# A change to a kernel

A Trainium2 kernel in Tile for eight cores. Each change is traced through the code before it is run; then its result is given, and at the end why.

## The inputs

From the reference program:

~~~python
kernel_name = 'mk_adj_resnorm_d2_adj_r2_6a0649'
~~~

The reference program's inputs, by name, type and shape, before any split over the cores:

~~~text
x: bfloat16 [2048, 256]
adj: bfloat16 [2048, 2048]
L1_gnn_W_sa: bfloat16 [256, 256]
L1_gnn_a_sa: bfloat16 [1, 512]
L1_gnn_W_gcnb: bfloat16 [256, 256]
L1_gnn_b_gcnb: bfloat16 [256]
L1_gnn_Wa: bfloat16 [1, 512]
L1_gnn_ba: bfloat16 [1]
L1_gnn_Wb: bfloat16 [1, 512]
L1_gnn_bb: bfloat16 [1]
~~~

## The kernel

This version passes the check below.

~~~python
from concourse import bass, mybir
from concourse.libnrt import PhysicalAddress, get_dma_mask_from_physical, logical_to_physical_core_id
F32 = mybir.dt.float32
BF16 = mybir.dt.bfloat16
ALU = mybir.AluOpType
ACT = mybir.ActivationFunctionType
ENG = mybir.EngineType
PSUM = bass.MemoryType.PSUM
GROUPS = [list(range(8))]
D = 256
PIECES = ((0, 0, 64), (0, 64, 128), (1, 0, 64), (1, 64, 128))
def input_shard_spec():
    return {"adj": (("core_a", "core_b", "hbm"), None)}
def kernel(tc, ins, outs):
    nc = tc.nc
    x, adj = ins["x"], ins["adj"]
    W_sa, a_sa = ins["L1_gnn_W_sa"], ins["L1_gnn_a_sa"]
    W_g, b_g = ins["L1_gnn_W_gcnb"], ins["L1_gnn_b_gcnb"]
    Wa, ba, Wb, bb = ins["L1_gnn_Wa"], ins["L1_gnn_ba"], ins["L1_gnn_Wb"], ins["L1_gnn_bb"]
    out = outs[0]
    V, S, G, T = nc.vector, nc.scalar, nc.gpsimd, nc.tensor
    AX = mybir.AxisListType.X
    with tc.tile_pool(name="c", bufs=1) as cp, tc.tile_pool(name="w", bufs=2) as wp, tc.tile_pool(
        name="ps", bufs=1, space=PSUM
    ) as pp, tc.manual_schedule(engines={ENG.PE, ENG.DVE, ENG.Activation, ENG.SP, ENG.Pool}):
        a0c = [cp.tile([128, 512], BF16, name=f"a0c{c}") for c in range(4)]
        a1h = [cp.tile([128, 1024], BF16, name=f"a1h{c}") for c in range(2)]
        a_nat = [[a[:] for a in a0c], [a1h[c // 2][:, (c % 2) * 512 : (c % 2 + 1) * 512] for c in range(4)]]
        m_nat = [[cp.tile([128, 512], BF16, name=f"m_nat{t}{c}") for c in range(4)] for t in range(2)]
        x_sb = [cp.tile([128, n, 257], BF16, name=f"x_sb{c}") for c, n in enumerate((4, 4, 4, 2, 2))]
        x_loc = cp.tile([128, 2, D], BF16, name="x_loc")
        wsa = cp.tile([128, 2, D], BF16, name="wsa")
        wsaT = cp.tile([128, 2, D], BF16, name="wsaT")
        wg = cp.tile([128, 2, 258], BF16, name="wg")
        wr2 = cp.tile([128, 2, 2], BF16, name="wr2")
        bg_row = cp.tile([1, 258], BF16, name="bg_row")
        a_col = cp.tile([128, 4], BF16, name="a_col")
        ones_m = cp.tile([128, 128], BF16, name="ones_m")
        ident = cp.tile([128, 128], BF16, name="ident")
        eps = cp.tile([128, 2], F32, name="eps")
        NH = cp.tile([128, 1], F32, name="NH")
        warm = cp.tile([128, 512], BF16, name="warm")
        dummy = cp.tile([128, 1], F32, name="dummy")
        at = cp.tile([128, 16, 256], BF16, name="at")
        nt = cp.tile([128, 16, 256], BF16, name="nt")
        edge = cp.tile([128, 16, 256], BF16, name="edge")
        eraw = cp.tile([128, 16, 256], BF16, name="eraw")
        sl_sb = cp.tile([128, 256], F32, name="sl_sb")
        et = cp.tile([128, 16, 256], BF16, name="et")
        x1p = [cp.tile([128, 258], BF16, name=f"x1p{t}") for t in range(2)]
        x1a = [cp.tile([128, 8, 128], BF16, name=f"x1a{t}") for t in range(2)]
        x1b = [cp.tile([128, 8, 130], BF16, name=f"x1b{t}") for t in range(2)]
        x1t = cp.tile([128, 2, 256], BF16, name="x1t")
        sr = [x1b[t][:, :, 128:130].bitcast(F32) for t in range(2)]
        msr = [cp.tile([128, 8, 1], F32, name=f"msr{t}") for t in range(2)]
        th = cp.tile([128, 2, 2], F32, name="th")
        sg = cp.tile([128, 2, 2], F32, name="sg")
        rat = cp.tile([128, 2], F32, name="rat")
        mul = cp.tile([128, 2], F32, name="mul")
        sgb = cp.tile([128, 2], F32, name="sgb")
        isg = cp.tile([128, 2], F32, name="isg")
        den = cp.tile([128, 2], F32, name="den")
        ca = cp.tile([128, 2], F32, name="ca")
        wl = cp.tile([128, 2], BF16, name="wl")
        pe = cp.tile([128, 2], F32, name="pe")
        uA = cp.tile([128, 2, 256], BF16, name="uA")
        dj = cp.tile([128, 2], F32, name="dj")
        hp = [cp.tile([128, 258], BF16, name=f"hp{t}") for t in range(2)]
        hg = [cp.tile([128, 8, 258], BF16, name=f"hg{t}") for t in range(2)]
        o_loc = [cp.tile([128, D], BF16, name=f"o_loc{t}") for t in range(2)]
        og = [cp.tile([128, 8, D], BF16, name=f"og{t}") for t in range(2)]
        V.memset(warm[:], 0.0)
        for c in range(5):
            V.memset(x_sb[c][:, :, 256:257], 1.0)
        V.memset(eps[:], 1e-5)
        V.memset(NH[:], -0.5)
        for t in range(2):
            V.memset(hp[t][:, 256:258], 1.0)
        V.memset(og[1][:], 0.0)
        xv = x.rearrange("(j p) d -> p j d", p=128)
        def load_a0(eng, c):
            eng.dma_start(a_nat[0][c], adj[0:128, c * 512 : (c + 1) * 512])
        def load_a1(eng, c):
            eng.dma_start(a1h[c][:], adj[128:256, c * 1024 : (c + 1) * 1024])
        def load_x(eng, c):
            lo, n = 4 * c if c < 4 else 14, x_sb[c].shape[1]
            eng.dma_start(x_sb[c][:, :, 0:256], xv[:, lo : lo + n, :])
        load_a0(nc.sync, 0)
        load_a0(S, 2)
        load_a0(nc.sync, 1)
        load_a0(S, 3)
        S.preload_act_table_set("natural_log_exp_and_others")
        load_a1(nc.sync, 0)
        load_a1(nc.sync, 1)
        load_x(nc.sync, 0)
        load_x(nc.sync, 1)
        load_x(nc.sync, 2)
        load_x(nc.sync, 3)
        load_x(nc.sync, 4)
        pid = nc.sync.partition_id()
        nc.sync.dma_start(x_loc[:], x[bass.ds(pid * 256, 256), :].rearrange("(t p) d -> p t d", t=2))
        nc.sync.dma_start(wsa[:], W_sa.rearrange("(k p) d -> p k d", p=128))
        G.memset(ident[:], 1.0)
        G.affine_select(
            out=ident[:], in_=ident[:], pattern=[[1, 128]], compare_op=ALU.is_equal, fill=0.0, base=0,
            channel_multiplier=-1,
        )
        G.memset(ones_m[:], 1.0)
        G.memset(og[0][:], 0.0)
        coll = tc.collective(
            replica_groups=GROUPS,
            shared_outs=[x1a[0][:], x1b[0][:], x1a[1][:], x1b[1][:], hg[0][:], hg[1][:], og[0][:], og[1][:]], sems=10,
        )
        cc = coll.__enter__()
        with nc.allow_non_contiguous_dma(reason="tiny"):
            nc.sync.dma_start(a_col[:], a_sa.rearrange("o (b p) -> (o p) b", p=128))
            for n, W in ((0, Wa), (1, Wb)):
                wv = W.rearrange("o (h k p) -> (o p) h k", p=128, k=2)
                nc.sync.dma_start(wg[:, :, 256 + n], wv[:, 0, :])
                nc.sync.dma_start(wr2[:, :, n], wv[:, 1, :])
            nc.sync.dma_start(bg_row[:, 0:256], b_g.rearrange("(o n) -> o n", o=1))
            nc.sync.dma_start(wg[:, :, 0:256], W_g.rearrange("(k p) d -> p k d", p=128))
            nc.sync.dma_start(bg_row[:, 256:257], ba.rearrange("(o n) -> o n", o=1))
            nc.sync.dma_start(bg_row[:, 257:258], bb.rearrange("(o n) -> o n", o=1))
        def bank(name, n, dt=F32):
            return pp.tile([128, 512], dt, name=name, tag=f"b{n}")
        def warmup(n, w):
            for _ in range(n):
                T.matmul(w, warm[:, 0:128], warm[:, 0 : w.shape[-1]], start=True, stop=True, skip_group_check=True)
        trs, trs_at = {}, {}
        def a_tr(t, g, n, eng=S):
            tr = bank(f"tr{t}{g}", n)
            trs[t, g] = tr
            for q in range(4):
                T.matmul(
                    tr[:, q * 128 : (q + 1) * 128], a_nat[t][g][:, q * 128 : (q + 1) * 128], ident[:],
                    start=(q == 0), stop=(q == 3), skip_group_check=True,
                )
            js, sl = slice(4 * g, 4 * g + 4), slice(t * 128, (t + 1) * 128)
            trs_at[t, g] = lambda e: (e.copy if e is S else e.tensor_copy)(
                at[:, js, sl], tr[:].rearrange("p (q i) -> p q i", q=4)
            )
            if eng is not None:
                trs_at[t, g](eng)
        def m_tr(t, g, eng):
            tr = trs[t, g]
            for q in range(4):
                T.matmul(
                    tr[:, q * 128 : (q + 1) * 128], m_nat[t][g][:, q * 128 : (q + 1) * 128], dg[t][:],
                    start=False, stop=(q == 3), skip_group_check=True,
                )
            if eng is not None:
                nt_evac(t, g, eng)
        def nt_evac(t, g, eng):
            js, sl = slice(4 * g, 4 * g + 4), slice(t * 128, (t + 1) * 128)
            (S.copy if eng is S else V.tensor_copy)(nt[:, js, sl], trs[t, g][:].rearrange("p (q i) -> p q i", q=4))
        def mm1(t, g, qs=range(4)):
            for q in qs:
                j = 4 * g + q
                T.matmul(
                    acc[t][:, 0:257], nt[:, j, t * 128 : (t + 1) * 128],
                    x_sb[g][:, q, :] if j < 14 else x_sb[4][:, j - 14, :],
                    start=(g == (0, 2)[t] and q == 0), stop=(g == (3, 1)[t] and q == 3),
                )
        srl = [x1p[t][:, 256:258].bitcast(F32) for t in range(2)]
        r_rep = cp.tile([128, 128], BF16, name="r_rep")
        cn = [cp.tile([128, 4], F32, name=f"cn{t}") for t in range(2)]
        dg = [cp.tile([128, 128], BF16, name=f"dg{t}") for t in range(2)]
        rr = [cp.tile([128, 1], F32, name=f"rr{t}") for t in range(2)]
        def count(t, c):
            V.tensor_scalar(
                out=m_nat[t][c][:], in0=a_nat[t][c], scalar1=0.0, scalar2=0.0, op0=ALU.is_gt, op1=ALU.add,
                accum_out=cn[t][:, c : c + 1],
            )
        def ratio(t):
            cj = wp.tile([128, 4], F32, name="cj")
            cm = wp.tile([128, 1], F32, name="cm")
            V.tensor_scalar(
                out=cj[:], in0=cn[t][:], scalar1=2.5e-25, scalar2=0.0, op0=ALU.max, op1=ALU.add, accum_out=cm[:]
            )
            G.tensor_tensor(out=rr[t][:], in0=cm[:], in1=NH[:], op=ALU.pow)
        def diag(t):
            V.tensor_scalar(out=dg[t][:], in0=ident[:], scalar1=rr[t][:], scalar2=None, op0=ALU.mult)
        def big(t, g, eng=V):
            js, sl = slice(4 * g, 4 * g + 4), slice(t * 128, (t + 1) * 128)
            if eng is V:
                eng.tensor_scalar(
                    out=edge[:, js, sl], in0=at[:, js, sl], scalar1=0.0, scalar2=None, op0=ALU.not_equal
                )
            else:
                eng.tensor_scalar(
                    out=edge[:, js, sl], in0=at[:, js, sl], scalar1=0.0, scalar2=0.0, op0=ALU.is_equal,
                    op1=ALU.is_equal,
                )
        def ln1(t, fill=()):
            w = wp.tile([128, D], F32, name="w")
            deg = acc[t][:, 256:257]
            V.scalar_tensor_tensor(
                out=w[:], in0=x_loc[:, t, :], scalar=deg, in1=acc[t][:, 0:256], op0=ALU.mult, op1=ALU.add
            )
            e2 = wp.tile([128, 1], F32, name="e2")
            V.tensor_scalar(out=e2[:], in0=deg, scalar1=deg, scalar2=1e-5, op0=ALU.mult, op1=ALU.mult)
            st = wp.tile([128, 6], F32, name="st")
            mv = wp.tile([128, 2], F32, name="mv")
            V.bn_stats(out=st[:], in_=w[:])
            V.bn_aggr(out=mv[:], in_=st[:])
            for f in fill:
                f()
            lv = wp.tile([128, 1], F32, name="lv")
            rs = wp.tile([128, 1], F32, name="rs")
            S.activation(lv[:], mv[:, 1:2], ACT.Ln, bias=e2[:])
            S.activation(rs[:], lv[:], ACT.Exp, scale=-0.5)
            def dot():
                d = wp.tile([128, 1], F32, name="dot")
                junk = wp.tile([128, D], F32, name="junk")
                V.scalar_tensor_tensor(
                    out=junk[:], in0=w[:], scalar=mv[:, 0:1], in1=mi[:, 0:256], op0=ALU.subtract, op1=ALU.mult,
                    accum_out=d[:],
                )
                return d
            if t == 1:
                d = dot()
            for lo, hi in ((0, 128), (128, 256)):
                V.tensor_scalar(
                    out=x1p[t][:, lo:hi], in0=w[:, lo:hi], scalar1=mv[:, 0:1], scalar2=rs[:],
                    op0=ALU.subtract, op1=ALU.mult,
                )
            if t == 0:
                d = dot()
            V.tensor_scalar(out=srl[t], in0=d[:], scalar1=rs[:], scalar2=None, op0=ALU.mult)
        incs = {}
        def send(s, dst, src):
            incs[s] = incs.get(s, 0) + cc.remote_dma_broadcast_einops(
                dst, src, remote_sem=cc.sems[s], repeat="R p f -> S p R f"
            )
        def left_a(t):
            sl = slice(t * 128, (t + 1) * 128)
            tx = bank("tx", 5 if t == 0 else 4, BF16)
            for k in range(2):
                T.transpose(tx[:, k * 128 : (k + 1) * 128], x1p[t][:, k * 128 : (k + 1) * 128], ident[:])
            (S.copy if t == 0 else V.tensor_copy)(x1t[:, :, sl], tx[:, 0:256].rearrange("p (k i) -> p k i", k=2))
        def left_b(t):
            for k in range(2):
                T.matmul(
                    sl_ps[:, t * 128 : (t + 1) * 128], wl[:, k : k + 1].to_broadcast([128, 128]), x1t[:, k, t * 128 : (t + 1) * 128],
                    start=(k == 0), stop=(k == 1), skip_group_check=True,
                )
        def left_c(t):
            S.copy(sl_sb[:, t * 128 : (t + 1) * 128], sl_ps[:, t * 128 : (t + 1) * 128])
        wps = bank("wps", 0)
        warmup(4, wps[:])
        warmup(1, wps[:, 0:128])
        for g in (0, 2, 1, 3):
            a_tr(0, g, 1 + g)
            count(0, g)
        ratio(0)
        count(1, 0)
        diag(0)
        a_tr(1, 0, 6)
        a_tr(1, 1, 5, eng=None)
        count(1, 1)
        count(1, 2)
        count(1, 3)
        ratio(1)
        m_tr(0, 0, S)
        m_tr(0, 2, S)
        m_tr(0, 1, V)
        m_tr(0, 3, None)
        a_tr(1, 2, 7)
        a_tr(1, 3, 0, eng=None)
        nt_evac(0, 3, S)
        trs_at[1, 3](S)
        mt = [cp.tile([128, 4, 128], BF16, name=f"mt{g}") for g in range(2)]
        hi = slice(128, 256)
        def positive(g):
            V.tensor_scalar(out=mt[g][:], in0=at[:, 4 * g : 4 * g + 4, hi], scalar1=0.0, scalar2=None, op0=ALU.is_gt)
        def scaled(eng, g):
            eng.tensor_tensor(
                out=mt[g][:], in0=mt[g][:], in1=r_rep[:].rearrange("p (o i) -> p o i", o=1).to_broadcast([128, 4, 128]),
                op=ALU.mult,
            )
        def summed(eng, g):
            eng.tensor_tensor(
                out=nt[:, 4 * g : 4 * g + 4, hi], in0=mt[g][:], in1=at[:, 4 * g : 4 * g + 4, hi], op=ALU.add
            )
        positive(0)
        diag(1)
        trs_at[1, 1](V)
        positive(1)
        acc = [bank("acc0", 1), None]
        mm1(0, 0)
        mm1(0, 1)
        rp = bank("rp", 2)
        T.matmul(rp[:, 0:128], ones_m[:], dg[1][:], start=True, stop=True)
        S.copy(r_rep[:], rp[:, 0:128])
        scaled(G, 1)
        summed(G, 1)
        scaled(V, 0)
        big(0, 2)
        m_tr(1, 2, S)
        mm1(0, 2)
        mm1(0, 3)
        m_tr(1, 3, S)
        acc[1] = bank("acc1", 6)
        mm1(1, 2, (0, 1))
        wtp = bank("wtp", 2, BF16)
        for b in range(2):
            for k in range(2):
                T.transpose(
                    wtp[:, (2 * b + k) * 128 : (2 * b + k + 1) * 128], wsa[:, k, b * 128 : (b + 1) * 128], ident[:]
                )
        S.copy(wsaT[:], wtp[:].rearrange("p (b d) -> p b d", b=2))
        mm1(1, 2, (2, 3))
        mm1(1, 3)
        mi = bank("mi", 3)
        for b in range(2):
            T.matmul(
                mi[:, 0:256], a_col[:, 2 + b : 3 + b].to_broadcast([128, 128]), wsaT[:, b, :], start=(b == 0),
                stop=(b == 1),
            )
        ln1(0, fill=(lambda: summed(V, 0), lambda: big(0, 1), lambda: big(0, 3)))
        mm1(1, 0)
        mm1(1, 1)
        send(0, x1a[0][:], x1p[0][:, 0:128])
        send(1, x1b[0][:].bitcast(F32), x1p[0][:, 128:258].bitcast(F32))
        big(0, 0, G)
        def decay(t):
            S.activation(dj[:, t : t + 1], srl[t], ACT.Exp, scale=-0.01)
            S.activation(hp[t][:, 256:257], srl[t], ACT.Exp, scale=-0.01)
        phs = [None, None]
        def project(t):
            ph = phs[t] = bank("ph", 2)
            for k in range(2):
                T.matmul(
                    ph[:, 0:256], x1t[:, k, t * 128 : (t + 1) * 128], wsa[:, k, :], start=(k == 0), stop=(k == 1)
                )
        def share(t):
            S.activation(hp[t][:, 0:256], phs[t][:, 0:256], ACT.Copy, scale=dj[:, t : t + 1])
        left_a(0)
        wlp = bank("wlp", 4)
        for k in range(2):
            for b in range(2):
                T.matmul(
                    wlp[:, k : k + 1], wsaT[:, b, k * 128 : (k + 1) * 128], a_col[:, b : b + 1],
                    start=(k == 0 and b == 0), stop=(b == 1), skip_group_check=True,
                )
        S.copy(wl[:], wlp[:, 0:2])
        decay(0)
        xmean = wp.tile([128, 1], F32, name="xmean")
        xj = wp.tile([128, D], BF16, name="xj")
        S.activation(xj[:], x1p[0][:, 0:256], ACT.Copy, scale=-1.0 / D, accum_out=xmean[:])
        fbs = [bank("fb0", 1), bank("fb1", 7)]
        for t in range(2):
            T.matmul(fbs[t][:, 0:258], ones_m[0:1, :], bg_row[:], start=True, stop=False, skip_group_check=True)
        project(0)
        sl_ps = bank("sl_ps", 5)
        left_b(0)
        UA = bank("UA", 0)
        def xs(t, r, k):
            return x1a[t][:, r, :] if k == 0 else x1b[t][:, r, 0:128]
        def mma(t, k):
            for r in range(8):
                T.matmul(
                    UA[:, k * 256 : (k + 1) * 256], xs(t, r, k), at[:, 2 * r + t, :],
                    start=(t == 0 and r == 0 and k == 0), stop=(t == 1 and r == 7), skip_group_check=True,
                )
        opened = set()
        def mme(t, h, rs, stop=False):
            for r in rs:
                T.matmul(
                    UE[h][:, 0:257], et[:, 2 * r + t, h * 128 : (h + 1) * 128], hg[t][:, r, 0:257],
                    start=h not in opened, stop=stop and r == rs[-1], skip_group_check=True,
                )
                opened.add(h)
        def escale(t):
            G.tensor_scalar(out=msr[t][:], in0=sr[t], scalar1=-0.99, scalar2=None, op0=ALU.mult)
        def eexp(t, r, lo=0, hi=256):
            j = 2 * r + t
            S.activation(eraw[:, j, lo:hi], sl_sb[:, lo:hi], ACT.Exp, bias=msr[t][:, r, :], scale=-0.99)
        def emin(t, r, n=1, lo=0, hi=256):
            js = slice(2 * r + t, 2 * (r + n - 1) + t + 1, 2)
            V.tensor_tensor(out=et[:, js, lo:hi], in0=eraw[:, js, lo:hi], in1=edge[:, js, lo:hi], op=ALU.min)
        scs = {}
        def esum(t, r):
            sc = scs[t, r] = wp.tile([128, 2, 256], F32, name="sc2", bufs=4)
            for q in range(2):
                V.tensor_scalar(
                    out=sc[:, q, :], in0=sl_sb[:], scalar1=sr[t][:, r + q, :], scalar2=0.0, op0=ALU.add, op1=ALU.max
                )
        def esum_pool(t, r, n, lo, hi):
            sc = scs[t, r] = wp.tile([128, n, hi - lo], F32, name="sc4", bufs=1)
            G.tensor_tensor(
                out=sc[:], in0=sl_sb[:, lo:hi].rearrange("p (o i) -> p o i", o=1).to_broadcast([128, n, hi - lo]),
                in1=sr[t][:, r : r + n, :].to_broadcast([128, n, hi - lo]), op=ALU.add,
            )
        def eexp2(t, r, n=2, lo=0, hi=256):
            js = slice(2 * r + t, 2 * (r + n - 1) + t + 1, 2)
            S.activation(eraw[:, js, lo:hi], scs[t, r][:], ACT.Exp, scale=-0.99)
        def emul(t, r):
            js = slice(2 * r + t, 2 * r + t + 3, 2)
            G.tensor_tensor(out=et[:, js, :], in0=eraw[:, js, :], in1=edge[:, js, :], op=ALU.mult)
        for i, ap in ((0, x1a[0]), (1, x1b[0])):
            cc.wait_inc(cc.sems[i], incs[i], acquire=[ap[:]])
        def mma_k(t, k, rs):
            for r in rs:
                T.matmul(
                    UA[:, k * 256 : (k + 1) * 256], xs(t, r, k), at[:, 2 * r + t, :],
                    start=(t == 0 and r == 0 and k == 0), stop=(t == 1 and r == 7), skip_group_check=True,
                )
        mma_k(0, 0, range(0, 8))
        escale(0)
        ln1(1)
        left_c(0)
        share(0)
        for r in range(4):
            eexp(0, r, 0, 128)
        send(3, x1a[1][:], x1p[1][:, 0:128])
        send(4, x1b[1][:].bitcast(F32), x1p[1][:, 128:258].bitcast(F32))
        send(2, hg[0][:], hp[0][:])
        mma_k(0, 1, range(0, 3))
        big(1, 0)
        big(1, 1)
        left_a(1)
        mma_k(0, 1, range(3, 7))
        big(1, 2)
        big(1, 3)
        left_b(1)
        left_c(1)
        decay(1)
        project(1)
        for i, ap in ((3, x1a[1]), (4, x1b[1]), (2, hg[0])):
            cc.wait_inc(cc.sems[i], incs[i], acquire=[ap[:]])
        mma_k(0, 1, range(7, 8))
        slc = bank("slc", 3)
        for t in range(2):
            for k in range(2):
                T.matmul(
                    slc[:, t : t + 1], x1t[:, k, t * 128 : (t + 1) * 128], wl[:, k : k + 1],
                    start=(t == 0 and k == 0), stop=(k == 1), skip_group_check=True,
                )
        for t in range(2):
            for k in range(2):
                T.matmul(
                    fbs[t][:, 256:258], x1t[:, k, t * 128 : (t + 1) * 128], wr2[:, k, :], start=False, stop=False,
                    skip_group_check=True,
                )
        mma(1, 0)
        mma(1, 1)
        UE = [bank("UE0", 6), bank("UE1", 4)]
        esum_pool(0, 0, 4, 128, 256)
        share(1)
        send(5, hg[1][:], hp[1][:])
        cc.wait_inc(cc.sems[5], incs[5], acquire=[hg[1][:]])
        escale(1)
        esum(0, 4)
        emin(0, 0, 4, 0, 128)
        eexp2(0, 4)
        emul(0, 4)
        esum(0, 6)
        eexp2(0, 0, 4, 128, 256)
        eexp2(0, 6)
        emul(0, 6)
        esum(1, 4)
        emin(0, 0, 4, 128, 256)
        esum(1, 6)
        eexp(1, 0)
        eexp(1, 1)
        eexp2(1, 4)
        emul(1, 4)
        V.tensor_copy(uA[:], UA[:].rearrange("p (k i) -> p k i", k=2))
        eexp2(1, 6)
        esum(1, 2)
        S.activation(pe[:], slc[:, 0:2], ACT.Exp, scale=0.01)
        eexp2(1, 2)
        emin(1, 0, 2)
        emin(1, 6, 2)
        V.tensor_scalar(out=pe[:], in0=pe[:], scalar1=1e-5, scalar2=None, op0=ALU.mult)
        mme(0, 0, (0, 1, 2, 3, 4, 5))
        mme(0, 1, (0, 1, 2, 3))
        for t in range(2):
            sl = slice(t * 128, (t + 1) * 128)
            for k in range(2):
                T.matmul(
                    fbs[t][:, 0:258], uA[:, k, sl], wg[:, k, :], start=False, stop=(k == 1), skip_group_check=True
                )
        mme(0, 0, (6, 7))
        mme(1, 0, (0, 1))
        for t in range(2):
            S.activation(th[:, t, :], fbs[t][:, 256:258], ACT.Exp, scale=-1.0)
        fc = [wp.tile([128, D], F32, name=f"fc{t}") for t in range(2)]
        S.copy(fc[0][:], fbs[0][:, 0:256])
        S.activation(dummy[:], eps[:, 0:1], ACT.Tanh)
        S.copy(fc[1][:], fbs[1][:, 0:256])
        emin(1, 2, 2)
        V.tensor_scalar(out=sg[:], in0=th[:], scalar1=1e15, scalar2=1.0, op0=ALU.min, op1=ALU.add)
        V.reciprocal(sgb[:], sg[:, :, 1])
        V.tensor_scalar(out=isg[:], in0=sg[:, :, 0], scalar1=2.0, scalar2=None, op0=ALU.mult)
        V.tensor_tensor(out=rat[:], in0=sg[:, :, 0], in1=sgb[:], op=ALU.mult)
        mme(1, 0, (6, 7, 4, 5, 2, 3), stop=True)
        mme(0, 1, (4, 5, 6, 7))
        mme(1, 1, (0, 1, 6, 7, 4, 5, 2, 3), stop=True)
        y2s = [None, None]
        rss = [wp.tile([128, 1], F32, name=f"rs2{t}") for t in range(2)]
        tsum, ysum, nmean = [wp.tile([128, 1], F32, name=n) for n in ("tsum", "ysum", "nmean")]
        def weight(t):
            for dst, k in ((mul, rat), (den, isg)):
                V.scalar_tensor_tensor(
                    out=dst[:, t : t + 1], in0=UE[t][:, 256:257], scalar=pe[:, t : t + 1], in1=k[:, t : t + 1],
                    op0=ALU.add, op1=ALU.mult,
                )
        def mix(t):
            t2 = wp.tile([128, D], F32, name="t2")
            V.scalar_tensor_tensor(
                out=t2[:], in0=fc[t][:], scalar=mul[:, t : t + 1], in1=UE[t][:, 0:256], op0=ALU.mult, op1=ALU.add
            )
            y2s[t] = t2
        def gate(t):
            V.reciprocal(ca[:, t : t + 1], den[:, t : t + 1])
            t3 = wp.tile([128, D], F32, name="t3")
            if t == 0:
                S.activation(t3[:], y2s[t][:], ACT.Tanh, scale=ca[:, t : t + 1], accum_out=tsum[:])
                G.tensor_scalar(
                    out=nmean[:], in0=tsum[:], scalar1=-0.5 / D, scalar2=xmean[:], op0=ALU.mult, op1=ALU.add
                )
            else:
                S.activation(t3[:], y2s[t][:], ACT.Tanh, scale=ca[:, t : t + 1])
            y2s[t] = t3
        def residual(t):
            y2 = wp.tile([128, D], F32, name="y2")
            V.scalar_tensor_tensor(
                out=y2[:], in0=y2s[t][:], scalar=0.5, in1=x1p[t][:, 0:256], op0=ALU.mult, op1=ALU.add
            )
            y2s[t] = y2
        def moments0():
            sq = wp.tile([128, D], F32, name="sq")
            S.activation(sq[:], y2s[0][:], ACT.Square, bias=nmean[:], accum_out=ysum[:])
            weight(1)
            mix(1)
            gate(1)
            S.activation(dummy[:], eps[:, 0:1], ACT.Sqrt)
            v = wp.tile([128, 1], F32, name="v2")
            V.tensor_scalar(out=v[:], in0=ysum[:], scalar1=1.0 / D, scalar2=1e-5, op0=ALU.mult, op1=ALU.add)
            G.tensor_tensor(out=rss[0][:], in0=v[:], in1=NH[:], op=ALU.pow)
        def finish0():
            V.tensor_scalar(
                out=o_loc[0][:], in0=y2s[0][:], scalar1=nmean[:], scalar2=rss[0][:], op0=ALU.add, op1=ALU.mult
            )
        def tail1():
            st = wp.tile([128, 6], F32, name="st2")
            mv = wp.tile([128, 2], F32, name="mv2")
            V.bn_stats(out=st[:], in_=y2s[1][:])
            V.bn_aggr(out=mv[:], in_=st[:])
            sd = wp.tile([128, 1], F32, name="sd2")
            S.activation(sd[:], mv[:, 1:2], ACT.Sqrt, bias=eps[:, 0:1])
            V.reciprocal(rss[1][:], sd[:])
            V.tensor_scalar(
                out=o_loc[1][:], in0=y2s[1][:], scalar1=mv[:, 0:1], scalar2=rss[1][:], op0=ALU.subtract, op1=ALU.mult
            )
        weight(0)
        mix(0)
        gate(0)
        residual(0)
        moments0()
        residual(1)
        finish0()
        tail1()
        ov = out.rearrange("(r t p) d -> t p r d", p=128, t=2)
        nc.sync.dma_start(ov[0][:, 0], o_loc[0][:])
        S.dma_start(ov[1][:, 0], o_loc[1][:])
        for arm in tc.SwitchCoreId([ENG.Pool]):
            me = arm.logical % 8
            dst = logical_to_physical_core_id(arm.logical - me, arm.node_id_4, trn_type="TRN2")
            pa = PhysicalAddress.from_phys(dst, node_id=arm.node_id_4)
            mask = get_dma_mask_from_physical(arm.pa.phys % 128, dst)
            if me != 0:
                for i, (t, lo, hi) in enumerate(PIECES):
                    cc.remote_dma(
                        og[t][lo:hi, me, :], o_loc[t][lo:hi, :], remote_sem=cc.sems[6 + i], pid=pa.pnc,
                        routing_id=pa.rid, dma_engine_mask=mask,
                    )
            if me == 0:
                total = 0
                for r in range(1, 8):
                    src = logical_to_physical_core_id(arm.logical - me + r, arm.node_id_4, trn_type="TRN2")
                    total += bin(get_dma_mask_from_physical(src, dst)).count("1")
                for i, (t, lo, hi) in enumerate(PIECES):
                    cc.wait_inc(cc.sems[6 + i], total, acquire=[og[t][lo:hi]])
        coll.__exit__(None, None, None)
        for t, lo, hi in PIECES:
            nc.sync.dma_start(ov[t][lo:hi, 1:8], og[t][lo:hi, 1:8])
~~~

## The check

Each version is built for the chip and then run in the instruction-level simulator with its race detector on. The run must end, and the outputs must be finite and agree with the reference within bounds. A version can fail by a data race, a semaphore race, a deadlock, NaN or inf, wrong values, a read of memory that it has not written, or a refusal by the build. The simulator fills memory that was never written with NaN and refuses most reads of bytes that still belong to an earlier tile. Tile gives a tile its slot at its first write; tiles of one tag take their slots in the order in which the code first writes them, while other ready work may be reordered; a deadlock over slots is found when the kernel is built.

## Change 1, to the kernel above

~~~diff
--- before.py
+++ after.py
@@ -374,31 +374,22 @@
                 opened.add(h)
         def escale(t):
             G.tensor_scalar(out=msr[t][:], in0=sr[t], scalar1=-0.99, scalar2=None, op0=ALU.mult)
-        def eexp(t, r, lo=0, hi=256):
-            j = 2 * r + t
-            S.activation(eraw[:, j, lo:hi], sl_sb[:, lo:hi], ACT.Exp, bias=msr[t][:, r, :], scale=-0.99)
-        def emin(t, r, n=1, lo=0, hi=256):
-            js = slice(2 * r + t, 2 * (r + n - 1) + t + 1, 2)
-            V.tensor_tensor(out=et[:, js, lo:hi], in0=eraw[:, js, lo:hi], in1=edge[:, js, lo:hi], op=ALU.min)
+        def eexp(t, r, h):
+            j, sl = 2 * r + t, slice(h * 128, (h + 1) * 128)
+            S.activation(eraw[:, j, sl], sl_sb[:, sl], ACT.Exp, bias=msr[t][:, r, :], scale=-0.99)
+        def four(ap, t, r, h):
+            return ap[:, 2 * r + t : 2 * r + t + 7 : 2, h * 128 : (h + 1) * 128]
         scs = {}
-        def esum(t, r):
-            sc = scs[t, r] = wp.tile([128, 2, 256], F32, name="sc2", bufs=4)
-            for q in range(2):
-                V.tensor_scalar(
-                    out=sc[:, q, :], in0=sl_sb[:], scalar1=sr[t][:, r + q, :], scalar2=0.0, op0=ALU.add, op1=ALU.max
-                )
-        def esum_pool(t, r, n, lo, hi):
-            sc = scs[t, r] = wp.tile([128, n, hi - lo], F32, name="sc4", bufs=1)
-            G.tensor_tensor(
-                out=sc[:], in0=sl_sb[:, lo:hi].rearrange("p (o i) -> p o i", o=1).to_broadcast([128, n, hi - lo]),
-                in1=sr[t][:, r : r + n, :].to_broadcast([128, n, hi - lo]), op=ALU.add,
-            )
-        def eexp2(t, r, n=2, lo=0, hi=256):
-            js = slice(2 * r + t, 2 * (r + n - 1) + t + 1, 2)
-            S.activation(eraw[:, js, lo:hi], scs[t, r][:], ACT.Exp, scale=-0.99)
-        def emul(t, r):
-            js = slice(2 * r + t, 2 * r + t + 3, 2)
-            G.tensor_tensor(out=et[:, js, :], in0=eraw[:, js, :], in1=edge[:, js, :], op=ALU.mult)
+        def esum(eng, t, r, h):
+            sc = scs[t, r, h] = wp.tile([128, 4, 128], F32, name=f"sc{t}{r}{h}", bufs=1)
+            eng.tensor_tensor(
+                out=sc[:], in0=sl_sb[:, h * 128 : (h + 1) * 128].rearrange("p (o i) -> p o i", o=1).to_broadcast([128, 4, 128]),
+                in1=sr[t][:, r : r + 4, :].to_broadcast([128, 4, 128]), op=ALU.add,
+            )
+        def eexp4(t, r, h):
+            S.activation(four(eraw, t, r, h), scs[t, r, h][:], ACT.Exp, scale=-0.99)
+        def emin(eng, t, r, h):
+            eng.tensor_tensor(out=four(et, t, r, h), in0=four(eraw, t, r, h), in1=four(edge, t, r, h), op=ALU.min)
         for i, ap in ((0, x1a[0]), (1, x1b[0])):
             cc.wait_inc(cc.sems[i], incs[i], acquire=[ap[:]])
         def mma_k(t, k, rs):
@@ -413,7 +404,7 @@
         left_c(0)
         share(0)
         for r in range(4):
-            eexp(0, r, 0, 128)
+            eexp(0, r, 0)
         send(3, x1a[1][:], x1p[1][:, 0:128])
         send(4, x1b[1][:].bitcast(F32), x1p[1][:, 128:258].bitcast(F32))
         send(2, hg[0][:], hp[0][:])
@@ -422,8 +413,9 @@
         big(1, 1)
         left_a(1)
         mma_k(0, 1, range(3, 7))
+        esum(V, 0, 4, 0)
         big(1, 2)
-        big(1, 3)
+        emin(V, 0, 0, 0)
         left_b(1)
         left_c(1)
         decay(1)
@@ -447,58 +439,53 @@
         mma(1, 0)
         mma(1, 1)
         UE = [bank("UE0", 6), bank("UE1", 4)]
-        esum_pool(0, 0, 4, 128, 256)
+        esum(G, 0, 0, 1)
         share(1)
         send(5, hg[1][:], hp[1][:])
         cc.wait_inc(cc.sems[5], incs[5], acquire=[hg[1][:]])
-        escale(1)
-        esum(0, 4)
-        emin(0, 0, 4, 0, 128)
-        eexp2(0, 4)
-        emul(0, 4)
-        esum(0, 6)
-        eexp2(0, 0, 4, 128, 256)
-        eexp2(0, 6)
-        emul(0, 6)
-        esum(1, 4)
-        emin(0, 0, 4, 128, 256)
-        esum(1, 6)
-        eexp(1, 0)
-        eexp(1, 1)
-        eexp2(1, 4)
-        emul(1, 4)
+        eexp4(0, 4, 0)
+        esum(V, 0, 4, 1)
+        esum(G, 1, 0, 1)
+        esum(G, 1, 4, 1)
+        esum(V, 1, 0, 0)
+        eexp4(0, 4, 1)
+        emin(V, 0, 4, 0)
+        esum(V, 1, 4, 0)
+        eexp4(1, 0, 0)
         V.tensor_copy(uA[:], UA[:].rearrange("p (k i) -> p k i", k=2))
-        eexp2(1, 6)
-        esum(1, 2)
+        eexp4(0, 0, 1)
+        emin(G, 0, 0, 1)
+        emin(V, 1, 0, 0)
+        eexp4(1, 4, 0)
+        emin(V, 1, 4, 0)
+        big(1, 3)
+        emin(G, 0, 4, 1)
         S.activation(pe[:], slc[:, 0:2], ACT.Exp, scale=0.01)
-        eexp2(1, 2)
-        emin(1, 0, 2)
-        emin(1, 6, 2)
+        eexp4(1, 0, 1)
+        emin(V, 1, 0, 1)
         V.tensor_scalar(out=pe[:], in0=pe[:], scalar1=1e-5, scalar2=None, op0=ALU.mult)
-        mme(0, 0, (0, 1, 2, 3, 4, 5))
-        mme(0, 1, (0, 1, 2, 3))
+        eexp4(1, 4, 1)
+        mme(0, 0, range(0, 8))
         for t in range(2):
             sl = slice(t * 128, (t + 1) * 128)
             for k in range(2):
                 T.matmul(
                     fbs[t][:, 0:258], uA[:, k, sl], wg[:, k, :], start=False, stop=(k == 1), skip_group_check=True
                 )
-        mme(0, 0, (6, 7))
-        mme(1, 0, (0, 1))
+        mme(1, 0, range(0, 8), stop=True)
         for t in range(2):
             S.activation(th[:, t, :], fbs[t][:, 256:258], ACT.Exp, scale=-1.0)
         fc = [wp.tile([128, D], F32, name=f"fc{t}") for t in range(2)]
         S.copy(fc[0][:], fbs[0][:, 0:256])
         S.activation(dummy[:], eps[:, 0:1], ACT.Tanh)
-        S.copy(fc[1][:], fbs[1][:, 0:256])
-        emin(1, 2, 2)
         V.tensor_scalar(out=sg[:], in0=th[:], scalar1=1e15, scalar2=1.0, op0=ALU.min, op1=ALU.add)
+        emin(V, 1, 4, 1)
         V.reciprocal(sgb[:], sg[:, :, 1])
         V.tensor_scalar(out=isg[:], in0=sg[:, :, 0], scalar1=2.0, scalar2=None, op0=ALU.mult)
         V.tensor_tensor(out=rat[:], in0=sg[:, :, 0], in1=sgb[:], op=ALU.mult)
-        mme(1, 0, (6, 7, 4, 5, 2, 3), stop=True)
-        mme(0, 1, (4, 5, 6, 7))
-        mme(1, 1, (0, 1, 6, 7, 4, 5, 2, 3), stop=True)
+        mme(0, 1, range(0, 4))
+        mme(1, 1, range(0, 8))
+        mme(0, 1, range(4, 8), stop=True)
         y2s = [None, None]
         rss = [wp.tile([128, 1], F32, name=f"rs2{t}") for t in range(2)]
         tsum, ysum, nmean = [wp.tile([128, 1], F32, name=n) for n in ("tsum", "ysum", "nmean")]
@@ -559,6 +546,7 @@
         weight(0)
         mix(0)
         gate(0)
+        S.copy(fc[1][:], fbs[1][:, 0:256])
         residual(0)
         moments0()
         residual(1)
~~~

### Trace

1. Hunks in order.
- Hunk 1, helpers: `eexp(t, r, h)` takes a half. `four` slices 16-row tiles at step 2. `esum(eng, t, r, h)` writes a [128, 4, 128] F32 tile, tag `sc{t}{r}{h}`, bufs=1. `eexp4` writes `eraw` and `emin(eng, ...)` writes `et`. Gone: the clamp `op1=ALU.max`, `emul`, `esum_pool`, tags sc2 and sc4.
- Hunk 2: call `eexp(0, r, 0)`.
- Hunk 3: adds `esum(V, 0, 4, 0)` and `emin(V, 0, 0, 0)`; removes `big(1, 3)` there.
- Hunk 4: new order of esum, eexp4 and emin; `big(1, 3)` returns later; `escale(1)` goes; mme calls are regrouped (UE0 bank b6, UE1 bank b4); the `fc[1]` copy leaves.
- Hunk 5: `S.copy(fc[1][:], fbs[1][:, 0:256])` stands after `gate(0)` (bank b7).
- No semaphore, send or wait line is altered.

2. Indices of `four`: `2 * r + t : 2 * r + t + 7 : 2`. For t=0, r=0 this is 0:7:2, rows 0, 2, 4, 6. For t=1, r=0 it is 1, 3, 5, 7. For t=0, r=4 it is 8:15:2, rows 8, 10, 12, 14. For t=1, r=4 it is 9:16:2, rows 9, 11, 13, 15. All lie below 16, with four rows each, so shapes are [128, 4, 128] on both sides.

3. Does the algebra survive without the clamp? The old clamped path gave exp(-0.99·max(s,0)) times `edge`. The new one gives min(exp(-0.99·s), edge) with edge 0 or 1. For edge 0 the exponential is positive, so the min is 0. For edge 1 the min is exp for s>0 and 1 otherwise. These are equal. The earlier version already used this form for t=0, r 0..3 and t=1, r 0..1.
An exp overflow would need s near -89; s is a sum of two projections of layer-normed rows. Nothing printed gives such a size.

4. Does each of the eight blocks (t, r, h) get eraw before emin? 
- (0,0,0): `eexp(0, r, 0)` for r 0..3 writes rows 0, 2, 4, 6, columns 0:128; `emin(V, 0, 0, 0)` follows.
- (0,4,0): esum V in hunk 3, eexp4 first in hunk 4, then emin V.
- (0,0,1): esum G, eexp4 after the uA copy, emin G next.
- (0,4,1): esum V, eexp4, then `emin(G, 0, 4, 1)` after `big(1, 3)`.
- (1,0,0): esum V, eexp4, emin V.
- (1,4,0): esum V, eexp4, emin V.
- (1,0,1): esum G, eexp4, emin V.
- (1,4,1): esum G, eexp4, and emin V among the sg lines.
Eight of eight, each with its writer above its reader. The dictionary keys match: seven esum calls, seven eexp4 calls, same triples.

5. Is `edge` ready at each emin? `big(t, g)` writes rows 4g..4g+3 in column half t. `emin(V, 0, 0, 0)` needs half 0, groups 0 and 1: `big(0, 1)` in ln1's fill and `big(0, 0, G)`, both far above. Groups 2 and 3 of half 0 come from `big(0, 2)` and the fill's `big(0, 3)`. Half 1, groups 0..2 come from `big(1, 0)`, `big(1, 1)`, `big(1, 2)`.
The moved `big(1, 3)` covers rows 12..15 of half 1. Its readers are `emin(G, 0, 4, 1)` (rows 12, 14) and `emin(V, 1, 4, 1)` (rows 13, 15). Both come after it in the code; the G reader is a cross-engine read of a tracked tile, which Tile orders.

6. Could the early `esum(V, 0, 4, 0)` read bytes not yet there? It reads `sl_sb[:, 0:128]`, written by `left_c(0)` above, and `sr[0][:, 4:8]`, a view of `x1b[0]`, acquired by the loop over `((0, x1a[0]), (1, x1b[0]))`. Good. The half-1 sums read `sl_sb[:, 128:256]`, after `left_c(1)`. The t=1 sums read x1b[1], acquired with semaphore 4 before them.

7. The removed `escale(1)` wrote msr[1]. Its only reader is `eexp` with t=1, and no such call remains. msr[1] is now a tile neither written nor read. Tile gives a slot at first write, so nothing waits on it; a complaint about an unused tile is not shown by any line.

8. Operand rules. V's esum: both inputs F32 in SBUF at partition 0, broadcast by step 0; `sr` starts at byte 256 of a 260-byte row, a multiple of 4. The Trainium skill's VectorE page warns about two SBUF inputs starting in different quadrants; both start in quadrant 0 here. `scaled` shows V taking a broadcast operand. G's `min` on bf16 touches SBUF only, so the GpSimd ban on PSUM is not met. That page set does not list which ALU ops Pool refuses; min there is the one new engine-and-op pair.
Each esum, eexp4 and emin instruction stays inside its partition, so the Q7 cross-core hazard does not arise.

9. Tags and space. Each of seven sc tags has one tile with one slot, so no slot is reused and no slot deadlock can form. Bytes: 7 × 2048 = 14336 against 4 × 2048 + 2048 = 10240, growth 4096. The large c tiles (five 8192-byte edge-like tiles, hg, og, m_nat, x_sb and so on) come to roughly 110 KiB and the w pool to a few tens more, well below about 208 KiB.

10. PE side. `mme(0, 0, range(0, 8))` opens UE0 at r=0 with start, reading even rows of half 0. `mme(1, 0, range(0, 8), stop=True)` adds odd rows; `rs[-1]` of the range is 7. UE1 opens at `mme(0, 1, range(0, 4))`, then t=1 all eight, then t=0 rows 4..7 with stop. Each half receives 16 products once. Only one group starts in each of b6 and b4, and neither bank is retagged later. The fbs matmuls between them land in b1 and b7 and need `uA`, copied above.
hg[0] and hg[1] are acquired before.

11. The late fc[1] copy: does anything overwrite or collide with b7? No later `bank` call exists; PE's last write there is the k=1 matmul for t=1. V reads UE in b6 and b4, never b7. The first reader of fc[1] is `mix(1)` inside `moments0()`, called after the copy. Copy needs no table switch between Tanh uses, since the Trainium skill's ScalarE page says cheap functions sit in every set.

12. Could the manual order hang? Every engine follows the code's order and each producer precedes its consumer in it, as step 4 lists. The Pool sums of t=1 stand after the wait on semaphore 5, whose sends precede it on all cores; no send was put behind a consumer of itself.

13. Weighing: no fault was found. The riskiest access is `emin(G, 0, 4, 1)`, which reads the moved edge rows 12 and 14; `big(1, 3)` directly above on V closes it. What remains is Pool's min at build and the unused msr[1]. The forecast is a pass.

Verdict before the run: it passes the check (chance of passing: 87 in 100).

### Result

The version was refused by the build.

~~~text
AssertionError: tensor_tensor on nc.gpsimd: min with in0 dt.bfloat16, in1 dt.bfloat16 and out dt.bfloat16 has no Pool-engine datapath: with a floating-point out the Pool engine runs only pow, or add, subtract and mult on floating-point inputs (neuron-cc: NCC_IBIR766 "the Pool engine only supports pow/add/subtract/mult for float TensorTensor", or NCC_IXCG966 / NCC_IXCG083 when in0 is a 32- or 64-bit integer); use nc.vector.tensor_tensor
~~~

## Trying a fix

Step 8 singled out Pool's min and step 13 left it open; the build refuses it. The message's three bfloat16 operands are `eraw`, `edge` and `et` in `emin(G, 0, 0, 1)` and again in `emin(G, 0, 4, 1)`. Without the clamp `mult` would be wrong, so both move to V.

~~~diff
--- before.py
+++ after.py
@@ -455,10 +455,10 @@
         V.tensor_copy(uA[:], UA[:].rearrange("p (k i) -> p k i", k=2))
         eexp4(0, 0, 1)
-        emin(G, 0, 0, 1)
+        emin(V, 0, 0, 1)
         emin(V, 1, 0, 0)
         eexp4(1, 4, 0)
         emin(V, 1, 4, 0)
         big(1, 3)
-        emin(G, 0, 4, 1)
+        emin(V, 0, 4, 1)
         S.activation(pe[:], slc[:, 0:2], ACT.Exp, scale=0.01)
         eexp4(1, 0, 1)
~~~

All eight `emin` calls now name V, which already took this bf16 min before the change; Pool keeps only `add` in its three sums. On V each moved line still follows its `eexp4`, and `big(1, 3)` stands above the second, so no wait cycle forms. No tile or byte is added. What could still surface is a fault hidden by the refusal, such as the unused `msr[1]`; that risk looks small. Chance of passing: 87 in 100.

The patched version passed the check.

The run confirms that Pool's min alone stopped the build, and that the unwritten `msr[1]` was no fault; the patched version was not run on a chip. The patch cures the fault for the check. It gives up Pool's share of the masking: both blocks now queue on `V`. Another place to mend is the sums and the operation: a sum clamped with `op1=ALU.max`, then `ALU.mult` on Pool. The two changed lines were tested only together.

## Why change 1 failed

The message states the deciding rule: with a floating-point out, a Pool `tensor_tensor` runs only pow, or add, subtract and mult. The kernel before the change kept within it: `emin` was hard-wired to `V`, Pool's masking was `emul` with `ALU.mult` on a clamped sum, and its other Pool `tensor_tensor` calls used add, mult or pow.

On a chip. The build refuses this version, so no program exists and nothing reaches a chip.

The trace in hindsight. Step 8 stopped short: "G's `min` on bf16 touches SBUF only, so the GpSimd ban on PSUM is not met." It settled the memory, named min as a new engine-and-op pair, and left the operation open. Step 13 then kept "Pool's min at build" as a leftover while calling `emin(G, 0, 4, 1)` riskiest only for its edge rows.

The printed code gave a sign: no earlier Pool `tensor_tensor` used min, and where Pool masked, the sum was clamped first. Step 3 proved the two forms equal without asking why both existed. It also wrote the old clamped path as always "times `edge`"; for t=1, r 2, 3, 6 and 7 the clamped exponential went through `emin` on `V`, with the same value.

Step 12 reads `cc.wait_inc` on semaphore 5 as something the Pool sums stand behind. By default it holds no engine; later accesses of `hg[1][:]` wait for it. That changes no result here.

To carry over. When an elementwise `tensor_tensor` is moved to Pool, check its ALU operation as well as its memory: by the message, a floating-point out allows only pow, add, subtract and mult. A min replaced by mult with a 0-or-1 mask needs the other factor clamped to at most 1.
